# A change to a kernel

A Trainium2 kernel in raw Bass. Each change is traced through the code before it is run; then its result is given, and at the end why.

## The inputs

From the reference program:

~~~python
kernel_name = 'mk_perceiver_d1_seqx_r4_b5f8c8'
~~~

The reference program's inputs, by name, type and shape:

~~~text
x: float32 [64, 32, 256]
ctx_768: float32 [64, 257, 192]
L0_xattn_Wq: float32 [256, 256]
L0_xattn_bq: float32 [256]
L0_xattn_Wk: float32 [192, 256]
L0_xattn_bk: float32 [256]
L0_xattn_Wv: float32 [192, 256]
L0_xattn_bv: float32 [256]
L0_xattn_Wo: float32 [256, 256]
L0_xattn_bo: float32 [256]
L0_attn_W: float32 [256, 256]
L0_attn_proj: float32 [256]
L0_attn_concat_w: float32 [256, 512]
L0_attn_concat_b: float32 [256]
L0_ffn_Wg: float32 [8, 256]
L0_ffn_W1: float32 [8, 1024, 256]
L0_ffn_b1: float32 [8, 1024]
L0_ffn_Wo: float32 [256, 512]
L0_ffn_bo: float32 [256]
~~~

## The kernel

This version passes the check below. Parts that the changes do not touch are left out, as marked.

~~~python
from contextlib import ExitStack
import numpy as np
import concourse.bass as bass
from concourse import mybir
ALU = mybir.AluOpType
ACT = mybir.ActivationFunctionType
AX = mybir.AxisListType
F32 = mybir.dt.float32
F32R = mybir.dt.float32r
F16 = mybir.dt.float16
I32 = mybir.dt.int32
T, NQ, C, CK, NK = 64, 32, 256, 192, 257
NKP = 258
NT = T * NQ
NTILE = NT // 128
# ... lines 16 to 18 left out
E, HF = 8, 512
NPAIR = T // 2
CH = 2
NS = 39
BASE = 16512
KB = 1024
C_ID = 0
# ... lines 26 to 34 left out
C_PE = 626
C_TH = 627
C_TOK = 643
C_END = 659
def constants():
    p = np.arange(128)
    c = np.zeros((128, C_END), np.float32)
    c[:, C_ID:C_ID + 128] = np.eye(128)
# ... lines 43 to 52 left out
    c[:, C_PE] = np.where(p % 32 < 8, p % 32, -1)
# ... lines 54 to 56 left out
def build(nc, d, out, vx_d, y_d, g_d):
    ctx = ExitStack()
    with ctx:
        def sem(name):
            return ctx.enter_context(nc.semaphore(name))
        B = [ctx.enter_context(nc.psum_tensor(f"bank{i}", [128, 512], F32)) for i in range(8)]
        top = [0]
        def area(start, end):
            top[0] = [BASE + int(start * KB), BASE + int(end * KB)]
        def put(name, shape, dt=F32):
            size = 2 if dt == F16 else 4
            for n in shape[1:]:
                size *= n
            size = -(-size // 32) * 32
            at, end = top[0]
            assert at + size <= end, (name, at + size - end)
            top[0][0] += size
            return nc.alloc_sbuf_tensor_at(name, shape, dt, offset=at)
        area(0, 27)
        cst = put("cst", [128, C_END])
        xb = put("xb", [128, NTILE, C])
        bcol = put("bcol", [128, 8])
        bcc = put("bcc", [128, 3, C])
        st = put("st", [128, NTILE, 6])
        mv = put("mv", [128, NTILE, 2])
        rs = put("rs", [128, NTILE])
        epw = put("epw", [128, 2, NTILE])
        WgT = put("WgT", [128, 2, E])
        gl = put("gl", [128, NTILE, E])
        g8 = put("g8", [128, NTILE, E])
        gi = put("gi", [128, NTILE, E], mybir.dt.uint32)
        oh = put("oh", [128, 2, NTILE, E])
        Mk = put("Mk", [128, NTILE, E])
        cum = put("cum", [128, NTILE + 1, E])
        gs = put("gs", [128, 4, NTILE])
        cmb = put("cmb", [128, 2, NTILE])
        area(27, 155)
        W1 = put("W1", [128, E * 2 * 2 * 1024], F32R)
        area(107, 123)
        OT = put("OT", [128, 2, NT])
        area(123, 139)
        Wo = put("Wo", [128, 2, C])
        WaR = put("WaR", [128, 2, 2, C], F32R)
        WcR = put("WcR", [128, 2, 2, 2 * C], F32R)
        ident = cst[:, C_ID:C_ID + 128]
# ... lines 102 to 136 left out
        s_v = sem("s_v")
        s_s = sem("s_s")
        s_t = sem("s_t")
        s_tt = sem("s_tt")
        s_o = sem("s_o")
        s_ot = sem("s_ot")
        s_cl = sem("s_cl")
        s_nm = sem("s_nm")
        s_pte = [sem("s_pte0"), sem("s_pte1")]
        s_kl = sem("s_kl")
# ... lines 147 to 160 stand in the diff
        s_pt = sem("s_pt")
        s_ote = sem("s_ote")
        area(27, 107)
        qh = put("qh", [128, 4, T, NQ])
        ql = put("ql", [128, 2, T, NQ])
        QH = put("QH", [128, 2, 4, 128], F32R)
        QL = put("QL", [128, 2, 2, 128], F32R)
        xnT = put("xnT", [128, 2, 512])
        qT = put("qT", [128, 2, 512])
        wA = put("wA", [128, 2, 2 * C])
        wH = put("wH", [128, 2, 2 * C], F32R)
        wL = put("wL", [128, 2, 2 * C], F32R)
        Wq = put("Wq", [128, 2, C])
        base = put("base", [128, C])
        c256 = put("c256", [128, 2, T])
        area(22.375, 27)
        lA = put("lA", [128, 2, 2, NKP], F32R)
        area(137, 139)
        Mb = put("Mb", [128, 2, C])
        area(139, 207.75)
# ... lines 181 to 197 left out
        cf = cst
        gm = cf[:, C_GM:C_GM + 4]
        om = cf[:, C_OM:C_OM + 4]
        pP = [B[2], B[3]]
        pT = [B[4], B[5]]
        pO = [B[6], B[7]]
# ... lines 204 to 208 left out
        with nc.Block() as block:
            @block.sync
            def _(sp):
# ... lines 212 to 216 left out
                sp.dma_start(cst[:, :], d["cst"]).then_inc(s_c, 16)
                sp.dma_start(Wq[:, :, :], d["Wq"].rearrange("(k p) n -> p k n", p=128)).then_inc(s_c, 16)
                sp.dma_start(bcol[:, :], d["bcol"]).then_inc(s_c, 16)
                for i, w in enumerate(("Wk", "Wv")):
                    o = i * C
                    sp.dma_start(wA[:, 0, o:o + C], d[w][0:128, :]).then_inc(s_w, 16)
                    sp.dma_start(wA[0:64, 1, o:o + C], d[w][128:192, :]).then_inc(s_w, 16)
                    sp.dma_start(wA[64:128, 1, o:o + C], d[w][128:192, :]).then_inc(s_w, 16)
# ... lines 225 to 237 left out
                sp.dma_start(bcc[:, :, :], bcast(d["brow"], 128)).then_inc(s_w3, 16)
# ... lines 239 to 247 left out
                for w in range(2):
                    sp.dma_start(bass.AP(tensor=vx_d.tensor, offset=w * 4 * T * 260,
# ... lines 250 to 277 left out
            def _(g):
# ... lines 279 to 285 left out
                def rstd(c):
# ... lines 287 to 290 left out
                    g.tensor_tensor(rs[:, k], mv[:, k, 1], epw[:, 0, k], ALU.add).then_inc(s_ep, 1)
# ... lines 292 to 294 left out
                def wlow(n, h):
# ... lines 296 to 298 left out
                    g.tensor_tensor(lo[:, c], wA[:, n % 2, c], hi[:, c].bitcast(F32), ALU.subtract).then_inc(s_wsd, 1)
                    g.wait_ge(s_wsd, 2 * n + h + 1)
                rstd(0)
                def split(j, n):
# ... lines 303 to 308 left out
                    if n < 2:
                        g.tensor_scalar(hA[:, b, n, :, :], cx[:, b, n, :, :], 1.0, None, ALU.mult).then_inc(s_hi, 1)
                    elif n == 2:
                        g.wait_ge(s_hi, 2 * j + 2)
                        g.tensor_tensor(lA[:, b, :, :], cx[:, b, 0, :, :], hA[:, b, 0, :, :].bitcast(F32), ALU.subtract
                                        ).then_inc(s_lo, 1)
                    else:
                        g.wait_ge(s_lo, 2 * j + 1)
                        g.tensor_tensor(hA[64:128, b, 1, :, :], cx[64:128, b, 1, :, :],
                                        hA[64:128, b, 1, :, :].bitcast(F32), ALU.subtract).then_inc(s_lo, 1)
                        g.wait_ge(s_lo, 2 * j + 2)
                def spread(i):
# ... lines 321 to 324 left out
                    g.tensor_tensor(QH[:, i % 2, :, :].rearrange("p g (h q) -> p g h q", h=4),
                                    qh[:, :, i, :].unsqueeze(2).broadcast_to([128, 4, 4, NQ]),
                                    gm.unsqueeze(1).unsqueeze(3).broadcast_to([128, 4, 4, NQ]), ALU.mult
                                    ).then_inc(s_qb, 1)
                    g.tensor_tensor(QL[:, i % 2, :, :].rearrange("p g (h q) -> p g h q", h=4),
                                    ql[:, :, i, :].unsqueeze(2).broadcast_to([128, 2, 4, NQ]),
                                    gm.unsqueeze(1).unsqueeze(3).broadcast_to([128, 2, 4, NQ]), ALU.mult
# ... lines 332 to 334 left out
                for i in range(T):
# ... lines 336 to 351 left out
                    g.tensor_copy(Pt[:, i % 2, :].rearrange("p (w g) -> p w g", w=3)[:, :, 0:4],
                                  Pm[:, i % 2, :, NK - 1].unsqueeze(1).broadcast_to([128, 3, 4])).then_inc(s_pt, 1)
# ... lines 354 to 361 left out
                    if 47 <= i < 47 + NTILE:
                        m = i - 47
                        g.tensor_tensor(xb[:, m, :], xb[:, m, :], base[:, :], ALU.add).then_inc(s_xbb, 1)
                        g.wait_ge(s_xbb, m + 1)
            @block.vector
            def _(v):
# ... lines 368 to 374 left out
                def xnorm(c):
                    v.wait_ge(s_mv, 4 * c + 4)
                    v.wait_ge(s_rs, c + 1)
                    for n in range(4 * c, 4 * c + 4):
                        v.tensor_scalar(xa[:, n, :], xa[:, n, :], mv[:, n, 0:1], rs[:, n:n + 1],
                                        ALU.subtract, ALU.mult).then_inc(s_xn, 1)
                def qevac(c):
                    for m in range(2):
# ... lines 383 to 385 left out
                        v.tensor_scalar(qT[:, m, :], pT[m][:, :], bcol[:, m:m + 1], 0.25, ALU.add, ALU.mult
                                        ).then_inc(s_qe, 1)
                def qsplit(c, n):
                    m, n = n // 6, n % 6
                    k = slice(16 * c, 16 * c + 16)
                    gg = n % 2
                    r = slice(64 * gg, 64 * gg + 64)
                    o = slice(64 * (1 - gg), 128 - 64 * gg)
                    src = qT[r, m, :].rearrange("p (t b) -> p t b", b=NQ)
                    v.wait_ge(s_qe, 2 * c + m + 1)
                    if n < 2:
                        v.tensor_copy(qh[r, 2 * m + gg, k, :].bitcast(F32R), src).then_inc(s_bd, 1)
                    elif n < 4:
                        v.tensor_copy(qh[o, 2 * m + gg, k, :].bitcast(F32R), src).then_inc(s_bd, 1)
                    else:
                        v.wait_ge(s_bd, 12 * c + 6 * m + gg + 1)
                        v.tensor_tensor(ql[r, m, k, :], src, qh[r, 2 * m + gg, k, :], ALU.subtract).then_inc(s_bd, 1)
# ... lines 403 to 408 left out
                v.tensor_tensor(wL[:, :, :], wA[:, :, :], wH[:, :, :].bitcast(F32), ALU.subtract).then_inc(s_wl, 1)
                qevac(0)
                v.wait_ge(s_vx, 1)
                vs = B[6][0:T, 0:C].rearrange("p (g c) -> p g c", g=4)
                v.tensor_copy(vx[:, 0, :, 0:64], vs).then_inc(s_vxe, 1)
                v.wait_ge(s_vxe, 1)
                v.tensor_tensor(vx[:, 1, :, 0:64], vs, vx[:, 0, :, 0:64].bitcast(F32), ALU.subtract).then_inc(s_vxe, 1)
                v.wait_ge(s_base, 1)
                v.tensor_tensor(base[:, :], B[7][:, 0:C], bcc[:, 0, :], ALU.add).then_inc(s_basee, 1)
                for n in range(12):
                    qsplit(0, n)
                def clip(i, g):
                    v.wait_ge(s_s, 4 * i + g + 1)
                    v.tensor_scalar(Sc[:, i % 2, g, :], B[g % 2][:, 0:NK], -CLAMP, -CLAMP, ALU.max, ALU.max,
                                    accum_out=mx[:, i % 2, g:g + 1]).then_inc(s_cl, 1)
                def negmax(i, p):
# ... lines 425 to 427 left out
                    v.tensor_scalar(nm[:, i % 2, 2 * p:2 * p + 2], mx[:, i % 2, 2 * p:2 * p + 2], CLAMP, -1.0,
                                    ALU.min, ALU.mult).then_inc(s_nm, 1)
                def klow(i, m):
                    v.wait_ge(s_ke, 4 * i + 2 * m + 2)
                    for gg in range(2):
                        r = slice(64 * gg, 64 * gg + 64)
                        o = slice(64 * (1 - gg), 128 - 64 * gg)
                        v.scalar_tensor_tensor(out=KS[o, i % 2, 2 * m + gg, :], in0=pP[(3 * i + m) % 2][r, 0:NKP],
                                               scalar=bcol[r, 2 + m:3 + m], in1=KS[r, i % 2, 2 * m + gg, :].bitcast(F32),
                                               op0=ALU.add, op1=ALU.subtract).then_inc(s_kl, 1)
                def taillow(i):
                    v.wait_ge(s_tte, i + 1)
                    n = 3 * (i + 2) + 1
                    v.tensor_tensor(PTt[64:96, i % 2, :], pP[n % 2][64:96, 384:512], PTt[64:96, i % 2, :].bitcast(F32),
                                    ALU.subtract).then_inc(s_ttl, 1)
# ... lines 443 to 447 left out
                def otsum(i):
                    v.wait_ge(s_ot, i + 1)
                    v.tensor_reduce(OT[:, :, :].rearrange("p m (b t) -> p m b t", t=T)[:, :, :, i],
                                    pO[i % 2][:, 0:C].rearrange("p (m h q) -> p m q h", m=2, h=4), AX.X, ALU.add
# ... lines 452 to 456 left out
                def rmask(i):
                    v.wait_ge(s_rc, i + 1)
                    v.tensor_tensor(rm[:, i % 2, :, :], rc[:, i % 2, :].unsqueeze(2).broadcast_to([128, 4, 4]),
                                    om.unsqueeze(1).broadcast_to([128, 4, 4]), ALU.mult).then_inc(s_rm, 1)
                def norm(i):
                    v.wait_ge(s_rm, i + 1)
                    v.tensor_tensor(Mb[:, i % 2, :].rearrange("p (g h c) -> p g h c", g=4, h=4),
                                    pO[i % 2][:, 0:260].rearrange("p (g c) -> p g c", g=4)[:, :, 0:64]
                                    .rearrange("p g (h c) -> p g h c", h=4),
                                    rm[:, i % 2, :, :].unsqueeze(3).broadcast_to([128, 4, 4, 16]), ALU.mult
# ... lines 467 to 508 left out
            def _(a):
                def qchunk(c):
                    for k in range(2):
# ... lines 512 to 514 left out
                        a.activation(xnT[:, k, :], pT[k][:, :], ACT.Copy).then_inc(s_t0e, 1)
                qchunk(0)
                for j in range(2):
                    a.wait_ge(s_cx[j], 48)
                    for n in range(2):
                        a.activation(hA[:, j, n, :, :], cx[:, j, n, :, :], ACT.Copy).then_inc(s_hi, 1)
                def kevac(i, m):
# ... lines 522 to 525 left out
                    for gg in range(2):
                        r = slice(64 * gg, 64 * gg + 64)
                        a.activation(KS[r, i % 2, 2 * m + gg, :], pP[n % 2][r, 0:NKP], ACT.Identity,
                                     bias=bcol[r, 2 + m:3 + m]).then_inc(s_ke, 1)
                def vevac(i):
# ... lines 531 to 534 left out
                    a.activation(Vs[:, i % 3, :, :, 0:64],
                                 pP[n % 2][:, :].rearrange("p (c g e) -> p c g e", c=2, g=4), ACT.Copy
                                 ).then_inc(s_ve, 1)
                def tevac(i):
# ... lines 539 to 542 left out
                    a.activation(PTt[:, i % 2, :], pP[n % 2][0:96, 384:512], ACT.Copy).then_inc(s_tte, 1)
                def ptevac(i, p):
                    a.wait_ge(s_t, 2 * i + p + 1)
                    a.activation(PT[:, i % 2, p, :, :].rearrange("p a b -> p (a b)"), pT[p][:, :], ACT.Copy
# ... lines 547 to 552 left out
                for i in range(-1, T + 2):
# ... lines 554 to 573 left out
                    if i in (8, 10, 28):
                        n = (8, 10, 28).index(i)
                        a.wait_ge([s_w2, s_w2, s_ws][n], [48, 48, 16][n])
                        a.activation(whalves(n)[0], wA[:, n % 2, :], ACT.Copy).then_inc(s_wsh, 1)
            @block.tensor
            def _(t):
# ... lines 580 to 620 left out
                def vproj(i):
                    n = 3 * i + 2
                    wait_pp(n)
                    for c in range(2):
                        for e, (x, w) in enumerate(terms((i // 2) % 2, i % 2)):
                            mm = t.matmul(pP[n % 2][:, C * c:C * c + C], x[:, 128 * c:128 * c + 128], w[:, C:2 * C],
                                          start=(e == 0), stop=(e == 4))
                    mm.then_inc(s_v, 1)
                def scores(i, p):
                    t.wait_ge(s_kl, 4 * i + 2 * p + 2)
                    t.wait_ge(s_qb, 2 * i + 2)
                    for gg in range(2):
                        if 4 * i + 2 * p >= 2:
                            t.wait_ge(s_cl, 4 * i + 2 * p - 1 + gg)
                        g = 2 * p + gg
                        r = slice(64 * gg, 64 * gg + 64)
                        t.matmul(B[gg][:, 0:NKP], QH[:, i % 2, g, :], KS[:, i % 2, g, :], start=True, stop=False)
                        t.matmul(B[gg][:, 0:NKP], QL[r, i % 2, p, :], KS[r, i % 2, g, :], start=False, stop=True
                                 ).then_inc(s_s, 1)
                def transp(i, p):
# ... lines 641 to 649 left out
                    for gg in range(2):
                        for c in range(2):
                            o = 256 * gg + 128 * c
                            mm = t.transpose(pT[p][:, o:o + 128], Pm[:, i % 2, 2 * p + gg, 128 * c:128 * c + 128], ident)
# ... lines 654 to 661 left out
                def pv(i):
# ... lines 663 to 666 left out
                    for p in range(2):
                        t.wait_ge(s_pte[p], i + 1)
                        for gg in range(2):
                            g = 2 * p + gg
                            for c in range(2):
                                t.matmul(pO[i % 2][:, 65 * g:65 * g + 65], PT[:, i % 2, p, 2 * gg + c, :],
# ... lines 673 to 689 left out
                for k in range(2):
                    K = 128 - 64 * k
                    mm = t.matmul(B[6][0:T, 0:C], c256[0:K, k, :], wA[0:K, k, C:2 * C], start=(k == 0), stop=(k == 1))
                mm.then_inc(s_vx, 1)
                for k in range(2):
                    mm = t.matmul(B[7][:, 0:C], bcol[:, 4 + k:5 + k].broadcast_to([128, 128]), Wo[:, k, :],
# ... lines 696 to 720 left out
                    if i >= 2:
                        gather(i - 2)
                    if i < 48 and i % 16 == 6:
                        qturn(i // 16 + 1)
                    if i < 48 and i % 16 == 7:
                        qproj(i // 16 + 1)
        area(139, 155)
        xTh = put("xTh", [128, 2, 512], F32R)
        xTl = put("xTl", [128, 2, 512], F32R)
        hp = put("hp", [128, 2, 512])
# ... lines 731 to 737 stand in the diff
        sm = put("sm", [128, 3, 4])
        Ab = put("Ab", [128, 2, 4, 128])
        AT = put("AT", [128, 4, 128])
        zs = put("zs", [128, 2, 512])
        yn = put("yn", [128, 4, C])
# ... lines 743 to 749 stand in the diff
        u_rs = sem("u_rs")
        u_xn = sem("u_xn")
        u_t = sem("u_t")
        u_te = sem("u_te")
        u_tl = sem("u_tl")
        u_h = sem("u_h")
        u_he = sem("u_he")
        u_sc = sem("u_sc")
        u_l = sem("u_l")
        u_ch = sem("u_ch")
# ... lines 760 to 775 left out
        f_rs = sem("f_rs")
        f_yn = sem("f_yn")
        f_yd = sem("f_yd")
        f_t = sem("f_t")
        f_hi = sem("f_hi")
        f_g = sem("f_g")
        f_gl = sem("f_gl")
        f_gs = sem("f_gs")
        f_ge = sem("f_ge")
        f_gt = sem("f_gt")
# ... lines 786 to 792 stand in the diff
        uses = [(("y", 0, h), u_x, h + 1) for h in range(2)]
        for k in range(7):
            if 0 <= k - 1 < 4:
                uses += [(("h", k - 1, m), u_he, 2 * (k - 1) + m + 1) for m in range(2)]
            if 0 <= k - 2 < 4:
                uses += [(("at", k - 2), u_ate, k - 1)]
            if 0 <= k - 1 < 4:
                uses += [(("s", k - 1), u_l, 2 * (k - 1) + 2)]
                uses += [(("xy", k - 1, j), u_ye, 4 * (k - 1) + j + 1) for j in range(4)]
# ... lines 802 to 812 left out
        def bank(*key):
            return B[place[key] % 8]
        def w1(q, part):
            o = (q // 2) * 4096 + part * 2048 + (q % 2) * 1024
            return W1[:, o:o + 1024]
        def load_piece(sp, q):
            if q >= NW:
                sp.wait_ge(w_l, q - NW + 1)
            sp.dma_start(stg[:, q % NW, :], d["W1T"][q // 2, 128 * (q % 2):128 * (q % 2) + 128, :]
                         ).then_inc(w_d[q % NW], 16)
        def highs(a, q):
# ... lines 824 to 829 left out
            a.activation(w1(q, 0), stg[:, q % NW, :], ACT.Copy).then_inc(w_h, 1)
        def lows(g, q):
            g.wait_ge(w_h, q + 1)
            g.tensor_tensor(w1(q, 1), stg[:, q % NW, :], w1(q, 0).bitcast(F32), ALU.subtract).then_inc(w_l, 1)
        PIECES = [[0, 1, 2], [3, 4], [5, 6], [7, 8], [9, 10], [11, 12], [13], [14, 15]]
        NW = 3
        with nc.Block() as block:
# ... lines 837 to 851 left out
            def _(t):
# ... lines 853 to 855 left out
                def take(*key):
# ... lines 857 to 860 left out
                    return B[n % 8]
                def attended(c):
                    for h in range(2):
                        b = take("y", c, h)
                        for jj in range(2):
                            j = 4 * c + 2 * h + jj
                            for m in range(2):
                                mm = t.matmul(b[:, C * jj:C * jj + C], OT[:, m, 128 * j:128 * j + 128], Wo[:, m, :],
# ... lines 869 to 871 left out
                for k in range(7):
# ... lines 873 to 892 left out
                    if 0 <= c < 4:
                        b = take("s", c)
                        t.wait_ge(u_he, 2 * c + 2)
                        for h in range(2):
                            mm = t.matmul(b[:, :], bcol[:, 6 + h:7 + h].broadcast_to([128, 128]), hp[:, h, :],
# ... lines 898 to 919 left out
                    if 0 <= c < 4:
                        t.wait_ge(u_ate, c + 1)
                        t.wait_ge(u_ye, 4 * c + 4)
                        for h in range(2):
                            b = take("ay", c, h)
                            for jj in range(2):
                                j = 2 * h + jj
                                mm = t.matmul(b[:, C * jj:C * jj + C], AT[:, j, :], XY[:, c % 2, j, C:2 * C],
# ... lines 928 to 930 left out
                    if 0 <= c < 4:
                        b = take("g", c)
                        t.wait_ge(f_hi, 2 * c + 2)
                        for j in range(4):
                            for h in range(2):
                                mm = t.matmul(b[:, E * j:E * j + E], gh[:, h, 128 * j:128 * j + 128], WgT[:, h, :],
# ... lines 937 to 948 left out
            def _(v):
# ... lines 950 to 954 left out
                def bc(ap):
                    return ap.unsqueeze(2).broadcast_to([128, 4, E])
                def gate(c):
                    k = slice(4 * c, 4 * c + 4)
                    v.wait_ge(f_g, c + 1)
                    v.tensor_copy(gl[:, k, :], bank("g", c)[:, 0:4 * E].rearrange("p (n e) -> p n e", e=E)
# ... lines 961 to 963 left out
                    v.tensor_tensor(gl[:, k, :], gl[:, k, :], bc(gs[:, 0, k]), ALU.subtract).then_inc(f_gs, 1)
                def choose(c):
                    k = slice(4 * c, 4 * c + 4)
                    v.wait_ge(f_ge, c + 1)
                    link(v.tensor_reduce(gs[:, 1, k], gl[:, k, :], AX.X, ALU.add))
                    link(v.reciprocal(gs[:, 2, k], gs[:, 1, k]))
                    link(v.tensor_tensor(gl[:, k, :], gl[:, k, :], bc(gs[:, 2, k]), ALU.mult))
# ... lines 971 to 977 left out
                    iot = cst[:, C_IOTA:C_IOTA + 8].unsqueeze(1).broadcast_to([128, 4, E])
                    v.tensor_tensor(oh[:, 0, k, :], iot, bc(gs[:, 0, k]), ALU.is_equal)
                    link(v.tensor_tensor(oh[:, 1, k, :], iot, bc(gs[:, 1, k]), ALU.is_equal))
                    link(v.tensor_tensor(Mk[:, k, :], oh[:, 0, k, :], oh[:, 1, k, :], ALU.add))
                    for j in range(4 * c, 4 * c + 4):
                        link(v.tensor_tensor(cum[:, j + 1, :], cum[:, j, :], Mk[:, j, :], ALU.add))
                    link(v.tensor_tensor(gs[:, 2, k], g8[:, k, 0], g8[:, k, 1], ALU.add))
                    link(v.tensor_scalar(gs[:, 2, k], gs[:, 2, k], 1e-9, None, ALU.add))
                    link(v.reciprocal(gs[:, 3, k], gs[:, 2, k]))
                    link(v.tensor_tensor(cmb[:, :, k], g8[:, k, 0:2].rearrange("p n a -> p a n"),
                                         gs[:, 3, k].unsqueeze(1).broadcast_to([128, 2, 4]), ALU.mult))
# ... lines 989 to 991 left out
                def first(k):
                    for h in range(2):
                        v.wait_ge(u_y, 2 * k + h + 1)
                        j = 4 * k + 2 * h
                        v.wait_ge(s_xbb, NTILE)
                        v.tensor_tensor(xb[:, j:j + 2, :], bank("y", k, h)[:, :].rearrange("p (a c) -> p a c", a=2),
                                        xb[:, j:j + 2, :], ALU.add).then_inc(u_x, 1)
# ... lines 999 to 1005 left out
                for k in range(7):
                    if k < 4:
# ... lines 1008 to 1011 left out
                        for j in range(4):
                            n = 4 * k + j
                            v.tensor_scalar(xn[:, j, :], xb[:, n, :], mv[:, n, 0:1], rs[:, n:n + 1],
                                            ALU.subtract, ALU.mult).then_inc(u_xn, 1)
                        for j in range(4):
                            n = 4 * k + j
                            v.wait_ge(u_xn, n + 1)
                            v.scalar_tensor_tensor(out=xb[:, n, :], in0=xn[:, j, :], scalar=m10, in1=xb[:, n, :],
                                                   op0=ALU.mult, op1=ALU.add).then_inc(u_b2, 1)
                    c = k - 1
                    if 0 <= c < 4:
# ... lines 1023 to 1025 left out
                        for h in range(2):
                            r = slice(64 * h, 64 * h + 64)
                            v.tensor_tensor(L[r, :, :],
                                            bank("s", c)[r, :].rearrange("p (j h s) -> p j h s", h=2, s=64)[:, :, h, :],
                                            cst[r, C_MN:C_MN + 64].unsqueeze(1).broadcast_to([64, 4, 64]), ALU.add
# ... lines 1031 to 1033 left out
                        v.tensor_tensor(L[:, :, :], L[:, :, :], sm[:, 0, :].unsqueeze(2).broadcast_to([128, 4, 64]),
                                        ALU.subtract).then_inc(u_sub, 1)
                    if 0 <= c < 4:
                        v.wait_ge(u_ex, c + 1)
                        link(v.tensor_reduce(sm[:, 1, :], L[:, :, :], AX.X, ALU.add))
                        link(v.reciprocal(sm[:, 2, :], sm[:, 1, :]))
                        v.wait_ge(u_az, 1)
                        for h in range(2):
                            r = slice(64 * h, 64 * h + 64)
                            v.tensor_tensor(Ab[r, c % 2, :, 64 * h:64 * h + 64], L[r, :, :],
                                            sm[r, 2, :].unsqueeze(2).broadcast_to([64, 4, 64]), ALU.mult
                                            ).then_inc(u_a, 1)
                    c = k - 2
                    if 0 <= c < 4:
                        for h in range(2):
# ... lines 1049 to 1052 left out
                            v.tensor_tensor(zs[:, h, :].rearrange("p (a c) -> p a c", a=2),
                                            bank("ay", c, h)[:, :].rearrange("p (a c) -> p a c", a=2),
                                            XY[:, c % 2, 2 * h:2 * h + 2, 0:C], ALU.add).then_inc(u_z, 1)
                    c = k - 2
                    if 0 <= c < 4:
                        for h in range(2):
# ... lines 1059 to 1061 left out
                            v.scalar_tensor_tensor(out=xb[:, j:j + 2, :],
                                                   in0=zs[:, h, :].rearrange("p (a c) -> p a c", a=2), scalar=m01,
                                                   in1=xb[:, j:j + 2, :], op0=ALU.mult, op1=ALU.add).then_inc(u_x3, 1)
# ... lines 1065 to 1072 left out
                    if k < 4:
                        for h in range(2):
                            v.wait_ge(u_te, 2 * k + h + 1)
                            v.tensor_tensor(xTl[:, h, :], bank("t", k, h)[:, :], xTh[:, h, :].bitcast(F32), ALU.subtract
# ... lines 1077 to 1079 left out
                    if 0 <= c < 4:
# ... lines 1081 to 1084 left out
                        for j in range(4):
                            n = 4 * c + j
                            v.tensor_scalar(yn[:, j, :], xb[:, n, :], mv[:, n, 0:1], rs[:, n:n + 1],
                                            ALU.subtract, ALU.mult).then_inc(f_yn, 1)
# ... lines 1089 to 1091 left out
            def _(g):
# ... lines 1093 to 1095 left out
                def rstd(c, ready, done):
                    k = slice(4 * c, 4 * c + 4)
                    g.wait_ge(ready, 4 * c + 4)
                    g.tensor_tensor(rs[:, k], mv[:, k, 1], epw[:, 0, k], ALU.add).then_inc(u_e, 1)
# ... lines 1100 to 1103 left out
                for k in range(7):
                    if 0 <= k - 1 < 4:
                        c = k - 1
                        for j in range(4):
                            g.wait_ge(u_ye, 4 * c + j + 1)
                            g.tensor_tensor(XY[:, c % 2, j, 0:C], XY[:, c % 2, j, 0:C], bcc[:, 1, :], ALU.add
# ... lines 1110 to 1118 left out
            def _(a):
                a.wait_ge(s_ote, T)
                for k in range(7):
# ... lines 1122 to 1129 left out
                    if 0 <= c < 4:
# ... lines 1131 to 1133 left out
                        a.activation(AT[:, :, :].rearrange("p j n -> p (j n)"), bank("at", c)[:, :], ACT.Copy
                                     ).then_inc(u_ate, 1)
                    c = k - 1
                    if 0 <= c < 4:
                        for j in range(4):
# ... lines 1139 to 1141 left out
                            a.activation(XY[:, c % 2, j, :], bank("xy", c, j)[:, :], ACT.Copy).then_inc(u_ye, 1)
# ... lines 1143 to 1146 left out
                    if 0 <= c < 4:
                        for h in range(2):
# ... lines 1149 to 1151 left out
                            a.activation(gh[:, h, :], bank("t3", c, h)[:, :], ACT.Copy).then_inc(f_hi, 1)
# ... lines 1153 to 1157 left out
                            a.activation(zs[:, h, :], zs[:, h, :], ACT.Tanh).then_inc(u_zt, 1)
                    if k < 4:
                        for h in range(2):
                            a.wait_ge(u_t, 2 * k + h + 1)
                            if k:
                                a.wait_ge(u_xy, 4 * k)
                            a.activation(xTh[:, h, :], bank("t", k, h)[:, :], ACT.Copy).then_inc(u_te, 1)
                    c = k - 3
                    if 0 <= c < 4:
                        a.wait_ge(f_gs, c + 1)
# ... lines 1168 to 1204 stand in the diff
        r_A = sem("r_A")
        r_B0 = sem("r_B0")
        r_B1 = sem("r_B1")
        r_i = sem("r_i")
        r_iv = sem("r_iv")
        r_ew = sem("r_ew")
        r_b3 = sem("r_b3")
        e_x = [sem(f"e_x{i}") for i in range(3)]
        e_t = sem("e_t")
# ... lines 1214 to 1219 stand in the diff
        c_g = [sem(f"c_g{i}") for i in range(4)]
        c_z = sem("c_z")
        c_m = sem("c_m")
        c_t = sem("c_t")
        c_te = sem("c_te")
        c_o = sem("c_o")
        c_f = sem("c_f")
        c_out = [sem(f"c_out{i}") for i in range(4)]
        def choice_rows(k):
            return B16[:, NTILE * k:NTILE * k + NTILE, :]
        def tb(i):
            return B[2 + i % 2]
        def ab(i):
            return [(B[4], B[5]), (B[6], B[7]), (B[0], B[1])][i % 3]
# ... lines 1234 to 1242 stand in the diff
                    sp.dma_start(g_d[128 * i:128 * i + 128, :], gg[:, i % 2, :]).then_inc(e_gd[i % 2], 16)
                od = out.rearrange("t (n b) c -> n b t c", b=2)
                for j in range(NTILE):
                    sp.wait_ge(c_f, j + 1)
                    sp.dma_start(od[j], fo[:, j % 4, :]).then_inc(c_out[j % 4], 16)
                for s in c_out:
# ... lines 1249 to 1255 stand in the diff
                for k in range(2):
                    g.wait_ge(r_B0, k + 1)
                    g.tensor_tensor(choice_rows(k), choice_rows(k),
                                    cst[:, C_TOK:C_TOK + NTILE].unsqueeze(2).broadcast_to([128, NTILE, 40]), ALU.mult
                                    ).then_inc(r_B1, 1)
                g.wait_ge(r_iv, 1)
                g.wait_ge(f_yd, 64)
                for i in range(NS):
                    if i >= 3:
                        g.wait_ge(e_t, i - 2)
                    g.indirect_dma_start(out=Xg[:, i % 3, :], out_offset=None, in_=y_d,
                                         in_offset=bass.IndirectOffsetOnAxis(ap=inv[:, i:i + 1], axis=0)
# ... lines 1268 to 1274 stand in the diff
                    for k in range(2):
                        g.indirect_dma_start(out=cg[:, j % 4, k, :], out_offset=None, in_=g_d,
# ... lines 1277 to 1286 stand in the diff
                    v.wait_ge(c_out[j % 4], 16 * (j // 4))
                v.tensor_tensor(fo[:, j % 4, :], B[4 + j % 4][:, 0:C], xb[:, j, :], ALU.add).then_inc(c_f, 1)
            @block.vector
            def _(v):
                cnt = [0]
                def link(ins):
                    cnt[0] += 1
                    ins.then_inc(r_c, 1)
                    v.wait_ge(r_c, cnt[0])
                v.wait_ge(u_ch, 1)
                v.tensor_copy(i16[:, :], cst[:, C_I128:C_I128 + 128]).then_inc(r_b, 1)
                v.wait_ge(r_p, 1)
                link(v.tensor_copy(ti[:, :], B[0][:, 128:136]))
                link(v.tensor_tensor(th[:, :, :], ti[:, :].unsqueeze(2).broadcast_to([128, E, 16]),
                                     cst[:, C_TH:C_TH + 16].unsqueeze(1).broadcast_to([128, E, 16]), ALU.is_gt))
                link(v.tensor_reduce(ti[:, :], th[:, :, :], AX.X, ALU.add))
                link(v.tensor_copy(tj[:, 0, :], ti[:, :]))
                a, b = 0, 1
                for s in (1, 2, 4):
                    v.tensor_copy(tj[:, b, 0:s], tj[:, a, 0:s]).then_inc(r_c, 1)
                    cnt[0] += 1
                    link(v.tensor_tensor(tj[:, b, s:E], tj[:, a, s:E], tj[:, a, 0:E - s], ALU.add))
                    a, b = b, a
                incl = tj[:, a, :]
                link(v.tensor_tensor(tj[:, 2, :], incl, ti[:, :], ALU.subtract))
                link(v.tensor_scalar(tj[:, 2, :], tj[:, 2, :], 128.0, None, ALU.mult))
                link(v.tensor_tensor(ps[:, :, :], B[0][:, 0:128].rearrange("p (n e) -> p n e", e=E),
                                     tj[:, 2, :].unsqueeze(1).broadcast_to([128, NTILE, E]), ALU.add))
                for k in range(2):
                    link(v.tensor_tensor(oh[:, k, :, :], oh[:, k, :, :], ps[:, :, :], ALU.mult))
                    link(v.tensor_reduce(pf[:, k, :], oh[:, k, :, :], AX.X, ALU.add))
                link(v.tensor_copy(pi[:, :, :], pf[:, :, :]))
                v.tensor_scalar(rq[:, 0, :, :], pi[:, :, :], 127, None, ALU.bitwise_and).then_inc(r_c, 1)
                cnt[0] += 1
# ... lines 1321 to 1326 stand in the diff
                                    ).then_inc(r_B0, 1)
                for n in range(32):
                    k, j = n // NTILE, n % NTILE
                    if n >= 4:
                        v.wait_ge(r_i, n - 3)
                    v.tensor_scalar(A16[:, n % 4, :], i16[:, :], rf[:, 0, k, j:j + 1], None, ALU.is_equal
                                    ).then_inc(r_A, 1)
                link(v.tensor_tensor(te[:, :, :], cst[:, C_I128:C_I128 + 40].unsqueeze(2).broadcast_to([128, 40, E]),
# ... lines 1335 to 1346 stand in the diff
                for i in range(NS):
                    v.wait_ge(e_hi, i + 1)
                    v.tensor_tensor(xl[:, i % 2, :, :].rearrange("p k n -> p (k n)"), tb(i)[:, 0:C],
                                    xh[:, i % 2, :, :].rearrange("p k n -> p (k n)").bitcast(F32), ALU.subtract
                                    ).then_inc(e_lo, 1)
                    if i:
                        glu(v, i - 1)
                    if i >= 2 and i - 2 < NTILE:
                        n = i - 2
                        v.scalar_tensor_tensor(out=xb[:, n, :], in0=bcc[:, 2, :], scalar=gs[:, 0, n:n + 1],
                                               in1=xb[:, n, :], op0=ALU.mult, op1=ALU.add).then_inc(r_b3, 1)
                glu(v, NS - 1)
                v.wait_ge(r_b3, NTILE)
                for j in range(NTILE):
# ... lines 1361 to 1363 left out
                    v.tensor_scalar(zc[:, j % 2, :], cg[:, j % 4, 0, :], cmb[:, 0, j:j + 1], None, ALU.mult
                                    ).then_inc(c_m, 1)
                    v.wait_ge(c_m, j + 1)
                    v.scalar_tensor_tensor(out=zc[:, j % 2, :], in0=cg[:, j % 4, 1, :], scalar=cmb[:, 1, j:j + 1],
                                           in1=zc[:, j % 2, :], op0=ALU.mult, op1=ALU.add).then_inc(c_z, 1)
                    if j >= 2:
                        final(v, j - 2)
                final(v, NTILE - 2)
                final(v, NTILE - 1)
            @block.scalar
            def _(a):
# ... lines 1375 to 1381 stand in the diff
                    highs(a, q)
                high(0)
# ... lines 1384 to 1393 stand in the diff
                        a.wait_ge(c_o, j - 1)
                    a.activation(zT[:, j % 2, :], B[j % 2][:, :], ACT.Copy).then_inc(c_te, 1)
            @block.tensor
            def _(t):
                t.wait_ge(u_ch, 73)
                M = Mk[:, :, :].rearrange("p n e -> p (n e)")
                t.matmul(B[0][:, 0:128], cst[:, C_U:C_U + 128], M, start=True, stop=False, skip_group_check=True)
                t.matmul(B[0][:, 0:128], cst[:, C_ONE:C_ONE + 128], cum[:, 0:NTILE, :].rearrange("p n e -> p (n e)"),
                         start=False, stop=True, skip_group_check=True)
                t.matmul(B[0][:, 128:136], cst[:, C_ONE:C_ONE + 128], cum[:, NTILE, :], start=True, stop=True,
                         skip_group_check=True).then_inc(r_p, 1)
                for n in range(32):
                    t.wait_ge(r_A, n + 1)
# ... lines 1407 to 1413 stand in the diff
                def turn(i):
                    t.wait_ge(e_x[i % 3], 16 * (i // 3 + 1))
                    if i >= 2:
                        t.wait_ge(e_lo, i - 1)
                    for k in range(2):
                        mm = t.transpose(tb(i)[:, 128 * k:128 * k + 128], Xg[:, i % 3, 128 * k:128 * k + 128], ident)
                    mm.then_inc(e_t, 1)
                turn(0)
# ... lines 1422 to 1441 stand in the diff
                        t.wait_ge(c_te, j - 1)
                    for m in range(4):
                        mm = t.transpose(B[j % 2][:, 128 * m:128 * m + 128], zc[:, j % 2, 128 * m:128 * m + 128], ident)
                    mm.then_inc(c_t, 1)
                t.wait_ge(w_o, 16)
                t.wait_ge(e_g, NS)
                back(0)
                for j in range(NTILE):
                    if j + 1 < NTILE:
# ... lines 1451 to 1454 left out
                    for m in range(4):
                        mm = t.matmul(B[4 + j % 4][:, 0:C], zT[:, j % 2, 128 * m:128 * m + 128], WoT[:, m, :],
                                      start=(m == 0), stop=(m == 3))
                    mm.then_inc(c_o, 1)
def bcast(ap, n, row=False):
    if row:
        return bass.AP(tensor=ap.tensor, offset=ap.offset, ap=[[0, n]] + list(ap.ap[1:]))
    return bass.AP(tensor=ap.tensor, offset=ap.offset, ap=[[0, n]] + list(ap.ap))
def kernel(**inputs):
# ... lines 1464 to 1469 left out
    arrays = {
        "x": a["x"],
        "cst": constants(),
# ... lines 1473 to 1485 left out
        "b1": a["L0_ffn_b1"],
# ... lines 1487 to 1490 left out
    out = nc.dram_tensor("out", [T, NQ, C], F32, kind="ExternalOutput").ap()
    vx_d = nc.dram_tensor("vx_d", [2, 4, T, 260], F32, kind="Internal").ap()
    y_d = nc.dram_tensor("y_d", [NT, C], F32, kind="Internal").ap()
    g_d = nc.dram_tensor("g_d", [NS * 128, HF], F32, kind="Internal").ap()
# ... lines 1495 to 1497 left out
~~~

## The check

Each version is built for the chip and then run in the instruction-level simulator with its race detector on. The run must end, and the outputs must be finite and agree with the reference within bounds. A version can fail by a data race, a semaphore race, a deadlock, NaN or inf, wrong values, a read of memory that it has not written, or a refusal by the build. The simulator fills memory that was never written with NaN and refuses most reads of bytes that still belong to an earlier tile. The race detector takes semaphore waits and drains, with what follows from them, as order. Queue order serves between TensorE's matmuls and transposes, except in the row-tile case below; on another engine it does not order a compute instruction's write after an earlier compute instruction's read, whatever the distance. It also counts as data races, when nothing orders them, two engines on one PSUM bank and 32-partition quadrant, reads included; two matmuls from different row tiles of one tiling mode into one bank and quadrant; and two Pool instructions in which different Q7 cores both read or both write the same 16 partitions, the cores being counted from each operand's start partition. A wait on an engine's compute instruction covers its earlier compute instructions. Most reads of SBUF or PSUM bytes last written under another tensor's name are refused, padding included.

## Change 1, to the kernel above

~~~diff
--- before.py
+++ after.py
@@ -147,14 +147,12 @@
         s_ttl = sem("s_ttl")
         s_vz2 = sem("s_vz2")
         s_qb = sem("s_qb")
-        s_qbl = sem("s_qbl")
         s_pz = sem("s_pz")
         s_cm = sem("s_cm")
         s_rc = sem("s_rc")
         s_rm = sem("s_rm")
         s_m = sem("s_m")
         s_ke = sem("s_ke")
-        s_pe = sem("s_pe")
         s_ve = sem("s_ve")
         s_tte = sem("s_tte")
         s_ex = sem("s_ex")
@@ -731,7 +729,6 @@
         xn = put("xn", [128, 4, C])
         area(155, 207.75)
         stg = put("stg", [128, 3, 1024])
-        b1h = put("b1h", [40, 1024], F32R)
         keep3 = top[0][0]
         XY = put("XY", [128, 2, 4, 512])
         L = put("L", [128, 4, 64])
@@ -743,7 +740,6 @@
         gh = put("gh", [128, 2, 512])
         u_y = sem("u_y")
         u_x = sem("u_x")
-        u_xb = sem("u_xb")
         u_st = sem("u_st")
         u_mv = sem("u_mv")
         u_e = sem("u_e")
@@ -786,7 +782,7 @@
         w_d = [sem(f"w_d{i}") for i in range(3)]
         w_h = sem("w_h")
         w_l = sem("w_l")
-        w_b = sem("w_b")
+        w_b = [sem(f"w_b{e}") for e in range(4)]
         w_o = sem("w_o")
         m01 = cst[:, C_M01:C_M01 + 1]
         m10 = cst[:, C_M01 + 1:C_M01 + 2]
@@ -1168,37 +1164,42 @@
                         a.activation(gl[:, 4 * c:4 * c + 4, :], gl[:, 4 * c:4 * c + 4, :], ACT.Exp).then_inc(f_ge, 1)
                     for q in PIECES[k][1:]:
                         highs(a, q)
-        top[0] = [keep3, BASE + int(207.75 * KB)]
-        WoT = put("WoT", [128, 4, C])
-        b1r = put("b1r", [40, 1024])
-        ti = put("ti", [128, E])
-        tj = put("tj", [128, 3, E])
-        th = put("th", [128, E, 16])
-        ps = put("ps", [128, NTILE, E])
-        pf = put("pf", [128, 2, NTILE])
-        pi = put("pi", [128, 2, NTILE], I32)
-        rq = put("rq", [128, 2, 2, NTILE], I32)
-        rf = put("rf", [128, 2, 2, NTILE])
-        te = put("te", [128, 40, E])
-        tf = put("tf", [128, 40])
-        ew = put("ew", [1, 40], I32)
-        sel = put("sel", [40, 40], F32R)
-        i16 = put("i16", [128, 128], F16)
-        A16 = put("A16", [128, 4, 128], F16)
-        B16 = put("B16", [128, 32, 40], F16)
-        inv = put("inv", [128, 40], I32)
+        area(155, 167)
         Xg = put("Xg", [128, 3, C])
         xh = put("xh", [128, 2, 2, 128], F32R)
         xl = put("xl", [128, 2, 2, 128], F32R)
+        woT_at = top[0][0]
+        WoT = put("WoT", [128, 4, C])
+        inv = put("inv", [128, 40], I32)
+        top[0][0] = woT_at
+        B16 = put("B16", [128, 32, 40], F16)
+        area(167, 207.75)
+        bb = put("bb", [128, E, 1024])
+        keep4 = top[0][0]
+        th = put("th", [128, E, 16])
+        ps = put("ps", [128, NTILE, E])
+        te = put("te", [128, 40, E])
+        A16 = put("A16", [128, 4, 128], F16)
+        top[0][0] = keep4
         sg = put("sg", [128, 2, 512])
         gg = put("gg", [128, 2, 512])
+        area(22.375, 23.875)
+        rq = put("rq", [128, 2, 2, NTILE], I32)
+        rf = put("rf", [128, 2, 2, NTILE])
+        ew = put("ew", [1, 2, 40], I32)
+        i16 = put("i16", [128, 128], F16)
+        area(26.3125, 27)
+        ti = put("ti", [128, E])
+        tj = put("tj", [128, 3, E])
+        pf = put("pf", [128, 2, NTILE])
+        pi = put("pi", [128, 2, NTILE], I32)
+        tf = put("tf", [128, 40])
         area(27, 60)
         cg = put("cg", [128, 4, 2, 512])
         zc = put("zc", [128, 2, 512])
         zT = put("zT", [128, 2, 512])
         fo = put("fo", [128, 4, C])
         r_b = sem("r_b")
-        r_z = sem("r_z")
         r_p = sem("r_p")
         r_c = sem("r_c")
         r_f = sem("r_f")
@@ -1214,6 +1215,7 @@
         e_hi = sem("e_hi")
         e_lo = sem("e_lo")
         e_h = sem("e_h")
+        e_ad = sem("e_ad")
         e_sg = sem("e_sg")
         e_g = sem("e_g")
         e_gd = [sem("e_gd0"), sem("e_gd1")]
@@ -1234,9 +1236,10 @@
         with nc.Block() as block:
             @block.sync
             def _(sp):
-                sp.wait_ge(r_z, 1)
-                sp.dma_start(b1r[0:8, :], d["b1"]).then_inc(w_b, 16)
-                sp.dma_start(b1r[32:40, :], d["b1"]).then_inc(w_b, 16)
+                for e in range(E):
+                    sp.dma_start(bb[:, e, :], bcast(d["b1"][e], 128)).then_inc(w_b[e // 2], 16)
+                sp.wait_ge(w_l, 16)
+                sp.wait_ge(r_i, 32)
                 sp.dma_start(WoT[:, :, :], d["fWoT"].rearrange("(k p) n -> p k n", p=128)).then_inc(w_o, 16)
                 for i in range(NS):
                     sp.wait_ge(e_g, i + 1)
@@ -1249,7 +1252,6 @@
                     sp.wait_ge(s, 64)
             @block.gpsimd
             def _(g):
-                g.memset(b1r[:, :], 0.0).then_inc(r_z, 1)
                 for q in PIECES[7]:
                     lows(g, q)
                 g.wait_ge(r_f, 1)
@@ -1268,7 +1270,7 @@
                                          ).then_inc(e_x[i % 3], 16)
                 g.wait_ge(e_gd[0], 16 * 20)
                 g.wait_ge(e_gd[1], 16 * 19)
-                g.wait_ge(e_h, NS)
+                g.wait_ge(e_h, 2 * NS)
                 for j in range(NTILE):
                     if j >= 4:
                         g.wait_ge(c_z, j - 3)
@@ -1277,10 +1279,23 @@
                                              in_offset=bass.IndirectOffsetOnAxis(ap=pi[:, k, j:j + 1], axis=0)
                                              ).then_inc(c_g[j % 4], 16)
             def glu(v, i):
-                v.wait_ge(e_sg, i + 1)
+                w = v.value_load(ew[0:1, 1, i:i + 1], min_val=0, max_val=(E - 1) * 1024)
+                bf = bb[:, :, :].rearrange("p e n -> p (e n)")
+                if i < E and i % 2 == 0:
+                    v.wait_ge(w_b[i // 2], 32)
+                v.wait_ge(e_h, 2 * i + 1)
+                if i >= 2:
+                    v.wait_ge(e_g, i - 1)
+                v.tensor_tensor(sg[:, i % 2, :], ab(i)[1][:, :], bf[:, bass.DynSlice(w + 512, 512)], ALU.add
+                                ).then_inc(e_ad, 1)
+                v.wait_ge(e_h, 2 * i + 2)
                 if i >= 2:
                     v.wait_ge(e_gd[i % 2], 16 * (i // 2))
-                v.tensor_tensor(gg[:, i % 2, :], ab(i)[0][:, :], sg[:, i % 2, :], ALU.mult).then_inc(e_g, 1)
+                v.tensor_tensor(gg[:, i % 2, :], ab(i)[0][:, :], bf[:, bass.DynSlice(w, 512)], ALU.add
+                                ).then_inc(e_ad, 1)
+                v.wait_ge(e_ad, 2 * i + 2)
+                v.wait_ge(e_sg, i + 1)
+                v.tensor_tensor(gg[:, i % 2, :], gg[:, i % 2, :], sg[:, i % 2, :], ALU.mult).then_inc(e_g, 1)
             def final(v, j):
                 v.wait_ge(c_o, j + 1)
                 if j >= 4:
@@ -1321,6 +1336,7 @@
                 link(v.tensor_scalar(rq[:, 1, :, :], pi[:, :, :], 7, None, ALU.logical_shift_right))
                 v.tensor_copy(rf[:, :, :, :], rq[:, :, :, :]).then_inc(r_f, 1)
                 v.wait_ge(r_f, 1)
+                v.wait_ge(w_l, 16)
                 for k in range(2):
                     v.tensor_tensor(choice_rows(k), i16[:, 0:40].unsqueeze(1).broadcast_to([128, NTILE, 40]),
                                     rf[:, 1, k, :].unsqueeze(2).broadcast_to([128, NTILE, 40]), ALU.is_equal
@@ -1335,12 +1351,9 @@
                                      incl.unsqueeze(1).broadcast_to([128, 40, E]), ALU.is_ge))
                 link(v.tensor_reduce(tf[:, :], te[:, :, :], AX.X, ALU.add))
                 link(v.tensor_scalar(tf[:, :], tf[:, :], float(E - 1), None, ALU.min))
-                v.tensor_scalar(ew[:, :], tf[0:1, :], 4096.0, None, ALU.mult).then_inc(r_ew, 1)
-                v.tensor_scalar(sel[:, :], tf[0:40, :], cst[0:40, C_PE:C_PE + 1], None, ALU.is_equal).then_inc(r_ew, 1)
-                v.wait_ge(w_b, 32)
-                v.tensor_copy(b1h[:, :], b1r[:, :]).then_inc(r_b, 1)
-                v.wait_ge(r_b, 2)
-                v.tensor_tensor(b1h[32:40, :], b1r[32:40, :], b1h[32:40, :].bitcast(F32), ALU.subtract).then_inc(r_b, 1)
+                v.tensor_scalar(ew[:, 0, :], tf[0:1, :], 4096.0, None, ALU.mult).then_inc(r_ew, 1)
+                v.tensor_scalar(ew[:, 1, :], tf[0:1, :], 1024.0, None, ALU.mult).then_inc(r_ew, 1)
+                v.wait_ge(w_l, 16)
                 v.wait_ge(r_i, 32)
                 v.tensor_copy(inv[:, :], B[1][:, 0:40]).then_inc(r_iv, 1)
                 link(v.tensor_tensor(gs[:, 0, :], cmb[:, 0, :], cmb[:, 1, :], ALU.add))
@@ -1375,7 +1388,7 @@
                 def high(i):
                     a.wait_ge(e_t, i + 1)
                     if i >= 2:
-                        a.wait_ge(e_h, i - 1)
+                        a.wait_ge(e_h, 2 * (i - 1))
                     a.activation(xh[:, i % 2, :, :].rearrange("p k n -> p (k n)"), tb(i)[:, 0:C], ACT.Copy
                                  ).then_inc(e_hi, 1)
                 for q in PIECES[7]:
@@ -1384,10 +1397,8 @@
                 for i in range(NS):
                     if i + 1 < NS:
                         high(i + 1)
-                    a.wait_ge(e_h, i + 1)
-                    if i >= 2:
-                        a.wait_ge(e_g, i - 1)
-                    a.activation(sg[:, i % 2, :], ab(i)[1][:, :], ACT.Sigmoid).then_inc(e_sg, 1)
+                    a.wait_ge(e_ad, 2 * i + 1)
+                    a.activation(sg[:, i % 2, :], sg[:, i % 2, :], ACT.Sigmoid).then_inc(e_sg, 1)
                 for j in range(NTILE):
                     a.wait_ge(c_t, j + 1)
                     if j >= 2:
@@ -1407,7 +1418,6 @@
                     t.wait_ge(r_B1, n // NTILE + 1)
                     t.matmul(B[1][:, 0:40], A16[:, n % 4, :], B16[:, n, :], start=(n == 0), stop=(n == 31)
                              ).then_inc(r_i, 1)
-                t.wait_ge(r_b, 3)
                 t.wait_ge(r_ew, 2)
                 t.wait_ge(w_l, 16)
                 t.wait_ge(r_iv, 1)
@@ -1422,20 +1432,19 @@
                 for i in range(NS):
                     if i + 1 < NS:
                         turn(i + 1)
-                    w = t.value_load(ew[0:1, i:i + 1], min_val=0, max_val=(E - 1) * 4096)
+                    w = t.value_load(ew[0:1, 0, i:i + 1], min_val=0, max_val=(E - 1) * 4096)
                     t.wait_ge(e_lo, i + 1)
                     if i >= 3:
-                        t.wait_ge(e_g, i - 2)
+                        t.wait_ge(e_ad, 2 * (i - 2))
                     for h in (1, 0):
                         o = ab(i)[h][:, :]
-                        t.matmul(o, sel[:, i:i + 1].broadcast_to([40, 128]), b1h[:, 512 * h:512 * h + 512],
-                                 start=True, stop=False)
                         for k in range(2):
                             for x, part in ((xh, 0), (xh, 1), (xl, 0)):
                                 mm = t.matmul(o, x[:, i % 2, k, :],
                                               W1[:, bass.DynSlice(w + (part * 2048 + k * 1024 + 512 * h), 512)],
-                                              start=False, stop=(k == 1 and part == 0 and x is xl))
-                    mm.then_inc(e_h, 1)
+                                              start=(k == 0 and part == 0 and x is xh),
+                                              stop=(k == 1 and part == 0 and x is xl))
+                        mm.then_inc(e_h, 1)
                 def back(j):
                     t.wait_ge(c_z, j + 1)
                     if j >= 2:
~~~

### Trace

1. Hunks in order.
 - `s_qbl`, `s_pe`, `u_xb`, `r_z` are removed; `w_b` becomes four semaphores and `e_ad` is new, so the count is unchanged.
 - `b1h` is removed, so `keep3` moves from 171 to 167 KiB and `XY` through `gh` slide down 4 KiB.
 - Last-block layout: `Xg`, `xh`, `xl`, `WoT`/`B16`, `inv` on `stg`; `bb` at 167; `th`, `ps`, `te`, `A16` under `sg`; small tensors at 22.375 and 26.3125.
 - sync: eight `bb` DMAs without a wait, then waits `w_l`, `r_i` before `WoT`.
 - gpsimd: the memset goes; the `e_h` wait doubles.
 - `glu`: two bias adds, `e_ad`, a register load, an SBUF product.
 - vector: `w_l` waits, a second `ew` row, no `sel`/`b1h`.
 - scalar: in-place sigmoid, `e_h` doubled.
 - tensor: no bias matmul, `e_h` per half, bank reuse on `e_ad`.

2. Space at 155: `Xg` 3072 + `xh` 2048 + `xl` 2048 = 7168, so `WoT` begins at 162 KiB, ends at 166, and `inv` adds 160 bytes: under 167. `B16` takes 2560 bytes at 162, clear of `inv`. At 167: `bb` is 8·1024·4 = 32768, giving 199. `sg` + `gg` = 8192, giving 207 of 207.75. `th`+`ps`+`te`+`A16` = 512+512+1280+1024 = 3328 bytes. It fits.

3. Small areas. Summing from zero: `cst` 2656, `xb` 19040, `bcol` 19072, `bcc` 22144, `st` 22528, `mv` 22656, `rs` 22720, `epw` 22848, `WgT` 22912. So 22.375 KiB is where `gl` starts; `g8` is 23424–23936 and `gi` 23936–24448. `rq` and `rf` land on `gl`, `ew` on `g8`, `i16` on `g8` and the first 64 bytes of `gi`. Is any of those three read later? The printed last block reads `oh`, `Mk`, `cum`, `gs`, `cmb` only, and the printed last reader of `g8` in `choose` is linked. `cmb` ends at 26912; the second area starts at 26944 and its 544 bytes end at 27488 of 27648. No live tensor is hit on the printed lines.

4. `stg` overlays. `B16` is written after `v.wait_ge(w_l, 16)`, and each `w_l` follows the scalar read through `w_h`. `inv` waits on the same. `Xg` is loaded after `g.wait_ge(r_iv, 1)`, hence after `w_l` 16. `xh` and `xl` follow `e_t`, later still. `WoT` over `B16`: `sp.wait_ge(r_i, 32)` covers the last matmul reading `B16`. Closed.

5. `sg` and `gg`, with `sg` over `te` and `A16`: the `te` reader is linked, and `v.wait_ge(r_i, 32)` covers the readers of `A16`. `glu` writes all 512 columns before the sigmoid reads them. Reads see `sg` data.

6. Semaphore counts in `glu`. Tile 0: `e_h` ≥ 1 is half 1 in bank 5, `e_ad` = 1, sigmoid; `e_h` ≥ 2 is half 0, `e_ad` = 2, `e_sg` 1, product, `e_g` 1. Tile 2: `e_g` ≥ 1 frees `sg[0]`; `e_gd[0]` ≥ 16 frees `gg[0]`. Tile 38: `e_h` 77 and 78, `e_ad` 78, `e_gd[0]` ≥ 304. Tensor at tile 3 waits `e_ad` ≥ 2, both adds of tile 0 on banks 4/5; at 38, 72, both adds of tile 35. `high(i)` waits `2*(i - 1)`, all of tile i−2. `xl` at tile i is protected by `glu(i-2)`, which waited `e_h` 2i−2.

7. Is there a cycle? Scalar trip i issues `high(i+1)` before waiting `e_ad` 2i+1; vector runs `glu(i)` after `e_hi` i+2, which that supplies. Tensor at i needs `e_lo` i+1, given before `glu(i-1)`. Sync needs `w_l` and `r_i`, both before the tile loop. No cycle appears.

8. Operands. `tensor_tensor` has one PSUM and one SBUF input and an SBUF output, which is legal. The largest column is 7·1024+512+512 = 8192, in bounds. `ew` before `value_load`: `glu(0)` runs after `e_hi` ≥ 2, which follows `turn(0)`, which follows `t.wait_ge(r_ew, 2)`. Closed by that wait.

9. Bias arrival. `w_b[i // 2]` is awaited at 32 at tiles 0, 2, 4, 6. The expert of a tile is set by counts; with 4096 choices over eight experts, about four tiles each, expert e comes after tile e. An analysis by whole possible range would object at tile 0; with actual offsets it holds.

10. `bb` spans 167–199 KiB and is written as the sync engine's first act. What was there? `XY` 16384 ends at 183 KiB, `L` 1024, `sm` 64, `Ab` 4096, `AT` 2048, `zs` 4096; `yn` is at 171008+27712 = 198720 to 202816 from a base of 167 KiB, that is 194.06–198.06 KiB. `gh` starts at 198.06. So `bb[:, 6, :]` (191–195) and `bb[:, 7, :]` (195–199) cover `yn` and the first part of `gh`.

11. Correction of a figure: 167 KiB is 171008 bytes, and 171008+27712 = 198720 = 194.06 KiB; the two agree.

12. Who still reads `yn`? It is stored to `y_d` by DMAs counted in `f_yd`. The printed wait on the last store is in the last block, on another engine: `g.wait_ge(f_yd, 64)`. Could the block boundary cover it? A boundary that joins engines does not by itself show that this store, queued by sync, finished reading. The Trainium skill's DMA page says two DMAs through the same queue are not ordered and that the ordering an author has is the completion semaphore. The sync lines of the second block, 837 to 851, are left out, so a wait there cannot be excluded.

13. Did the earlier layout meet this? Relative to `keep3`, old `gg` lay at 27136–31232 and `yn` at 27712–31808; old `sg` ended at 27136. Thus only `gg` touched `yn`, and `gg` was written behind `g.wait_ge(f_yd, 64)` through `e_x`, `e_t`, `e_h`. The new DMAs skip that chain. The removed `sp.wait_ge(r_z, 1)` was also sync's only opening wait, so `gh`, read by tensor for the last gate, relies on the block boundary alone.

14. Weighing: counts, space and tile loop hold. The exposed access is the DMA write of `bb[:, 6:8, :]` against the last `yn` store, at the very start of the last block, with no printed ordering. The forecast is a data race; the chance of passing rests on an unseen wait in sync or a stronger block boundary.

Verdict before the run: it fails with a data race (chance of passing: 36 in 100).

### Result

The version passed the check.

## Why change 1 passed

A near version read memory that it had not written, or went out of bounds:

~~~text
RuntimeError: Attempt to read data for sbuf tensor cmb_65 (id: 22) accessed memory that's potentially conflicting with
  - ti_11477 (line 74, 
~~~

From that version to this one (the hunks that bear on the fault; 12 others are left out):

~~~diff
--- before.py
+++ after.py
@@ -1193,5 +1189,5 @@
         ew = put("ew", [1, 2, 40], I32)
         i16 = put("i16", [128, 128], F16)
-        area(26.25, 27)
+        area(26.3125, 27)
         ti = put("ti", [128, E])
         tj = put("tj", [128, 3, E])
~~~

The easiest place to break is the second small area, which starts just above `cmb`, the last gate tensor and still live. Summed from `area(0, 27)`, `gs` ends at 26784 and `cmb` takes 128 bytes, so it ends at 26912. `area(26.3125, 27)` starts at 26944, leaving 32 bytes clear. Its tensors need 544 bytes and end at 27488, below 27648.

The near version had `area(26.25, 27)`, which is 26880. There `ti` (32 bytes) covers 26880 to 26912, exactly `cmb[:, 1, 8:16]`. The vector engine writes `ti`, and `cmb` is still live. Its first printed read afterwards is `link(v.tensor_tensor(gs[:, 0, :], cmb[:, 0, :], cmb[:, 1, :], ALU.add))`, likely the read refused. The message names exactly `cmb` and `ti`.

The deciding rule is the check's own, that most reads of bytes last written under another tensor's name are refused. The overlap itself follows from the code's addresses. On a chip the second-choice weights of eight tiles would hold tile-count data (not run).

For `bb` over `yn` and `gh`, the pass shows that the simulator found order. No printed sync wait supplies it, so the exact source stays unknown. The bias reads are held by `v.wait_ge(w_b[i // 2], 32)`.

The trace in hindsight. Step 14 went wrong. The overlap of `bb[:, 6:8, :]` with `yn` is computed correctly, but "with no printed ordering" was turned into a forecast of a race, although step 12 itself said that a wait could not be excluded. The printed code shows only `g.wait_ge(f_yd, 64)` on another engine. That left the point open, not decided, and the passing version has no such detected race.

Step 3 had the decisive sum right: `cmb` to 26912, new area from 26944.

Step 9 argued from "about four tiles each". What the waits need is that tile i never uses an expert above i, or above i + 1 where i is even, and this holds if no expert is without a tile. An empty expert among the first ones could let a tile read `bb` before its wait (not run).

Step 5 looked only at `sg` and `gg`. The tensors `th`, `ps`, `te` and `A16` also lie on the old `gh`. The vector engine's `v.wait_ge(f_g, c + 1)` in `gate` orders their writes after the last `gh` matmul.

To carry over. When scratch tensors are placed by hand-written KiB offsets beside live ones, add up the padded sizes in bytes and compare the start with the end of the last live tensor. A missing printed wait across a block boundary leaves the question open and does not establish a race.
